# A change to a kernel

A Trainium2 kernel in raw Bass. Each change is traced through the code before it is run; then its result is given, and at the end why.

## The inputs

From the reference program:

~~~python
kernel_name = 'mk_prb_d2_jaxref_r8_3f05f6'
~~~

The reference program's inputs, by name, type and shape:

~~~text
L0_attn_x: float32 [2, 512, 256]
L0_attn_Wq: float32 [128, 256]
L0_attn_Wk: float32 [128, 256]
L0_attn_Wv: float32 [256, 256]
L0_attn_Wo: float32 [256, 256]
L0_ffn_gate_w: float32 [64, 256]
L0_ffn_w1: float32 [64, 176, 256]
L0_ffn_w2: float32 [64, 256, 176]
L0_ffn_w3: float32 [64, 176, 256]
L0_ffn_sw1: float32 [352, 256]
L0_ffn_sw2: float32 [256, 352]
L0_ffn_sw3: float32 [352, 256]
L1_attn_time_maa_k: float32 [1, 1, 256]
L1_attn_time_maa_v: float32 [1, 1, 256]
L1_attn_time_maa_r: float32 [1, 1, 256]
L1_attn_time_maa_g: float32 [1, 1, 256]
L1_attn_time_decay: float32 [32, 1]
L1_attn_time_faaaa: float32 [32, 1]
L1_attn_Wr: float32 [256, 256]
L1_attn_Wk: float32 [256, 256]
L1_attn_Wv: float32 [256, 256]
L1_attn_Wg: float32 [256, 256]
L1_attn_Wo: float32 [256, 256]
L1_attn_gamma: float32 [256]
L1_attn_beta: float32 [256]
L1_ffn_w_fc: float32 [640, 256]
L1_ffn_w_proj: float32 [256, 640]
~~~

## The kernel

This version passes the check below. Parts that the changes do not touch are left out, as marked.

~~~python
import numpy as np
import concourse.bass as bass
from concourse import mybir
from contextlib import ExitStack
F32 = mybir.dt.float32
BF16 = mybir.dt.bfloat16
I32 = mybir.dt.int32
U32 = mybir.dt.uint32
ALU = mybir.AluOpType
ACT = mybir.ActivationFunctionType
AX = mybir.AxisListType.X
P = 128
B, S, D = 2, 512, 256
N = B * S
NT = N // P
TPB = NT // B
DC = D // P
LN_EPS = 1e-5
H0, TOPK, DV = 128, 32, 2
Q4 = P // TOPK
HG = H0 // Q4
PARTS = 3
ROWS = PARTS * PARTS * 2 * Q4
COLS = 1 + 2 * DV
E, INTER, KSEL, CAP = 64, 176, 6, 128
SHARED = 2 * INTER
IC = INTER // 2
SROWS = [128, 128, SHARED - 256]
TAB = D + E
PAD = N + CAP
H1, HN = 32, 8
HH = P // HN
GN_EPS = 1e-5 * 144
FF = 640
FC = FF // P
CONST = {}
# ... lines 37 to 39 left out
NCONST = sum(n for _, n in CONST.values())
# ... lines 41 to 55 left out
def block_kernel(nc, x, consts, w_qk, w_v, w_gate, w_sh13, w_sh2, w_o0, w_13, w_2, maa, td_row, td_col, u_row,
# ... lines 57 to 59 left out
    tok_tab = nc.dram_tensor("tok_tab", (PAD, TAB), F32, kind="Internal").ap()
    val_tab = nc.dram_tensor("val_tab", (N * H0, DV), F32, kind="Internal").ap()
    q_dram = nc.dram_tensor("q_dram", (PARTS, 2 * Q4, B, HG, S), BF16, kind="Internal").ap()
    k_dram = nc.dram_tensor("k_dram", (PARTS, 2, B, H0, TOPK), BF16, kind="Internal").ap()
    routed = [nc.dram_tensor(f"routed{i}", (PAD, D), F32, kind="Internal").ap() for i in range(2)]
    ctx = ExitStack()
    with ctx:
        def sb(name, shape, dt=F32):
            return ctx.enter_context(nc.sbuf_tensor(name, shape, dt))
        def sem(name):
            return ctx.enter_context(nc.semaphore(name))
        xs = sb("xs", [P, NT, D])
        xn = sb("xn", [P, NT, TAB])
# ... lines 73 to 84 left out
        def const(name):
            at, n = CONST[name]
            return cst[:, at:at + n]
        ident = const("ident")
        BIGW = 44000
        big = sb("big", [P, BIGW])
        used = [0]
        def carve(words, rows=P, at=None):
            start = used[0] if at is None else at
            if at is None:
                used[0] += words
            assert start + words <= BIGW, (start, words)
            return big[0:rows, start:start + words]
        def v3(ap, a, n):
            return ap.rearrange("p (a n) -> p a n", a=a)
# ... lines 100 to 129 left out
        sk = carve(B * HG * P // 2, ROWS).bitcast(BF16).rearrange("p (g n) -> p g n", g=B * HG)
        sk_all = carve(B * HG * P // 2, at=sk_at)
        racc = [v3(carve(NT * D, at=sk_at + i * NT * D), NT, D) for i in range(2)]
        ex_at = used[0]
        ex = v3(carve(4 * S), 4, S)
        avT = carve(S)
        sgb = v3(carve(3 * S, at=ex_at), 3, S)
        W13 = DC * 2 * INTER
        ring_at = used[0]
        carve(4 * (W13 + 2 * D))
        w13r = [v3(carve(W13, at=ring_at + r * (W13 + 2 * D)), DC, 2 * INTER) for r in range(4)]
        w2r = [v3(carve(2 * D, IC, at=ring_at + r * (W13 + 2 * D) + W13), 2, D) for r in range(4)]
        q32 = v3(carve(2 * N, at=ring_at), 2, N)
        qrest = v3(carve(2 * N, at=ring_at + 2 * N), 2, N)
        nat_at = used[0]
        carve(NT * D + S + 2 * CAP)
        vnat = v3(carve(NT * D, at=nat_at), NT, D)
        slotk = carve(S, at=nat_at + NT * D)
        slots = carve(CAP, at=nat_at + NT * D + S)
        slotr = carve(CAP, at=nat_at + NT * D + S + CAP)
        qmask = v3(carve(NT * H0), NT, H0)
        hs = v3(carve(3 * N), 3, N)
        sidx = carve(E).bitcast(I32)
        rt8 = v3(carve(NT * 8), NT, 8)
# ... lines 154 to 176 left out
        edrow = carve(H1)
# ... lines 178 to 199 left out
        wmask = carve(H1 * P).rearrange("p (h n) -> p h n", h=H1)
        assert used[0] <= moe_at, (used[0], moe_at)
        PS = [ctx.enter_context(nc.psum_tensor(f"ps{i}", [P, 512], F32)) for i in range(8)]
# ... lines 203 to 225 left out
        s_gate = sem("gates_ready")
# ... lines 227 to 236 left out
        s_qmp = sem("qT_in_psum")
# ... lines 238 to 240 left out
        s_hs = sem("shared_hidden_ready")
        s_tab = sem("token_table_stored")
        s_vtab = sem("value_table_stored")
# ... lines 244 to 248 left out
        s_vg = sem("values_gathered")
# ... lines 250 to 261 left out
        s_sc = [sem(f"routed_added{i}") for i in range(2)]
        s_vpr = sem("values_placed")
        s_lp = sem("attn_logits_in_psum")
# ... lines 265 to 271 left out
        s_racc = sem("routed_loaded")
# ... lines 273 to 281 left out
        s_tsum = sem("thresholds_ready")
# ... lines 283 to 285 left out
        s_wm1 = sem("decay_tables_exp")
# ... lines 287 to 320 left out
        s_o = sem("out_ready")
        s_out = sem("out_stored")
        s_dve = sem("vector_chain")
        NPAIR = 3 * B
        NG = B * 8
        LAST = NG - 1
        oT_at = [(), (0, 1, 2), (3, 4, 5), (6, 7)]
        SLOTS = 4
        UNITS = B * TPB * 2
        block = ctx.enter_context(nc.Block())
        @block.sync
        def _(sp):
            for b in range(B):
# ... lines 334 to 344 left out
            sp.wait_ge(s_fill, 1)
            sp.dma_start(tok_tab[N:PAD, :], zero).then_inc(s_tab, 16)
            sp.wait_ge(s_v, NT)
            sp.dma_start(val_tab.rearrange("(t p h) d -> p t (h d)", p=P, h=H0), vnat).then_inc(s_vtab, 16)
            sp.wait_ge(s_qpart, 2)
            for side in range(2):
                for h4 in range(Q4):
                    for a in range(PARTS):
                        sp.dma_start(q_dram[a, side * Q4 + h4, :, :, :].rearrange("b g n -> g b n"),
                                     qparts[HG * h4:HG * (h4 + 1), side, a, :].rearrange("p (b n) -> p b n", b=B))\
                          .then_inc(s_qst, 16)
            def weights(u, group):
                sp.dma_start(w13r[u].rearrange("p c n -> p (c n)").unsqueeze(1), w13_v[u, :, group, :])\
                  .then_inc(s_wm[u], 16)
                sp.dma_start(w2r[u].rearrange("p c n -> p (c n)").unsqueeze(1), w2_v[u, :, group, :])\
                  .then_inc(s_wm[u], 16)
            w13_v = w_13.rearrange("(g u) p c n -> u p g (c n)", u=SLOTS)
            w2_v = w_2.rearrange("(g u) p c n -> u p g (c n)", u=SLOTS)
            sp.wait_ge(s_qmp, 2)
            for u in range(SLOTS):
                weights(u, slice(0, 1))
            sp.wait_ge(s_gate, 1)
            sp.dma_start(tok_tab[0:N, :].rearrange("(t p) d -> p t d", p=P), xn[:, :, :]).then_inc(s_tab, 16)
            sp.wait_ge(s_dk, 1)
            for b in range(B):
                for side in range(2):
                    n = (2 * b + side) * TOPK
                    sp.dma_start(k_dram[:, side, b, :, :].rearrange("a h j -> h a j"), dkparts[:, :, n:n + TOPK])\
                      .then_inc(s_kst, 16)
            sp.wait_ge(s_kst, 16 * 2 * B)
            sp.wait_ge(s_fill, 2)
            for side in range(2):
                for h4 in range(Q4):
                    for b in range(B):
                        first = side * Q4 + h4
                        sp.dma_start(sk[first:first + 17:8, b * HG:(b + 1) * HG, TOPK * h4:TOPK * (h4 + 1)],
                                     k_dram[:, side, b, HG * h4:HG * (h4 + 1), :]).then_inc(s_skl, 16)
            sp.wait_ge(s_skl, 16 * 2 * Q4 * B)
# ... lines 383 to 387 left out
            def q_rows(group):
                for a in range(PARTS):
                    for ap in range(PARTS):
                        first = (a * PARTS + ap) * 2 * Q4
                        sp.dma_start(qx[first:first + 2 * Q4, :, :].rearrange("r c n -> r (c n)").unsqueeze(1),
                                     q_v[a, :, group, :]).then_inc(s_qxl, 16)
            sp.wait_ge(s_qst, 16 * 2 * PARTS * Q4)
            q_rows(slice(0, 1))
            sp.wait_ge(s_lp, 4)
            q_rows(slice(1, 2))
            def next_weights(g, u, group):
                sp.wait_ge(s_yp, g * SLOTS + (u - SLOTS + 1))
                weights(u, group)
            with sp.Fori(1, E // SLOTS - 1) as g:
                for u in range(SLOTS):
                    next_weights(g, u, bass.ds(g, 1))
                    if u == 1:
                        sp.wait_ge(s_lp, g * 4 + 4)
                        q_rows(bass.ds(g + 1, 1))
            for u in range(SLOTS):
                next_weights(E // SLOTS - 1, u, slice(E // SLOTS - 1, E // SLOTS))
            sp.wait_ge(s_y, E + 1)
            sp.dma_start(w5, w_rkvgo).then_inc(s_w5, 16)
            sp.dma_start(edrow, td_row.partition_broadcast(P)).then_inc(s_l1c, 16)
            sp.dma_start(urow, u_row.partition_broadcast(P)).then_inc(s_l1c, 16)
            sp.dma_start(edcol, td_col).then_inc(s_l1c, 16)
            sp.dma_start(maat, maa).then_inc(s_l1c, 16)
            sp.dma_start(gb[:, 0, :], gamma.partition_broadcast(P)).then_inc(s_gb, 16)
            sp.dma_start(gb[:, 1, :], beta.partition_broadcast(P)).then_inc(s_gb, 16)
            sp.wait_ge(s_lp, NG * 4)
            for i in range(2):
                sp.wait_ge(s_sc[i], 16 * (1 + E // 2))
                sp.dma_start(racc[i], routed[i][0:N, :].rearrange("(t p) d -> p t d", p=P)).then_inc(s_racc, 16)
            for t in range(NT):
                sp.wait_ge(s_o, t + 1)
                sp.dma_start(out_v[:, t, :], xs[:, t, :]).then_inc(s_out, 16)
            sp.wait_ge(s_out, 16 * NT)
        @block.gpsimd
        def _(pool):
# ... lines 427 to 436 left out
            for i in range(2):
                nc.gpsimd.dma_start(routed[i].rearrange("(r p) d -> p r d", p=P),
                                    zero[:, 0:D].rearrange("p (a d) -> p a d", a=1).broadcast_to([P, PAD // P, D]))\
                  .then_inc(s_sc[i], 16)
            def rsqrt(n, half):
                t = slice(half * TPB, (half + 1) * TPB)
                pool.wait_ge(s_var, B * n + half + 1)
                nc.gpsimd.tensor_tensor(rstd[:, 1, t], rstd[:, 0, t], rsm[:, 2, t], ALU.pow).then_inc(s_rstd, 1)
# ... lines 445 to 451 left out
            for side in range(2):
                nc.gpsimd.tensor_tensor(qparts[:, side, 2, :], qrest[:, side, :], qparts[:, side, 1, :], ALU.subtract)\
                  .then_inc(s_qpart, 1)
            def value_gather(n):
                group, rest = divmod(n, 8)
                if n == NV // B:
                    pool.wait_ge(s_vidx, 2)
                side, c = divmod(rest, 4)
                b, g4 = divmod(group, 8)
                col = (2 * b + side) * HG + 4 * g4 + c
                nc.gpsimd.indirect_dma_start(vals[:, group, side, c, :], None, val_tab,
                                             bass.IndirectOffsetOnAxis(ap=vidxT[:, col:col + 1], axis=0))\
                  .then_inc(s_vg if n >= 8 else s_vg0, 16)
            def token_gather(e):
                if e >= SLOTS:
                    pool.wait_ge(s_y, e - SLOTS + 2)
                nc.gpsimd.indirect_dma_start(xe[:, e % SLOTS, :], None, tok_tab,
                                             bass.IndirectOffsetOnAxis(ap=sidx[:, e:e + 1], axis=0))\
                  .then_inc(s_xe[e % SLOTS], 16)
            def routed_add(e):
                pool.wait_ge(s_y, e + 2)
                pool.wait_ge(s_sc[e % 2], 16 * (1 + e // 2))
                nc.gpsimd.indirect_dma_start(routed[e % 2], bass.IndirectOffsetOnAxis(ap=sidx[:, e:e + 1], axis=0),
                                             ye[:, e % 2, :], None, compute_op=ALU.add)\
                  .then_inc(s_sc[e % 2], 16)
            NV = B * 2 * HG
            FIRST = 44
            pool.wait_ge(s_vidx, 1)
            pool.wait_ge(s_vtab, 16)
            done = 0
            while done < FIRST:
                value_gather(done)
                done += 1
            pool.wait_ge(s_sidx, 1)
            pool.wait_ge(s_tab, 32)
            for e in range(3):
                token_gather(e)
            for e in range(E):
                if e + 3 < E:
                    token_gather(e + 3)
                for _ in range(2 if e % 2 else 1):
                    if done < NV:
                        value_gather(done)
                        done += 1
                routed_add(e)
            assert done == NV
            for half in range(B):
                rsqrt(1, half)
            pool.wait_ge(s_wm1, 1)
            nc.gpsimd.affine_select(out=wmask, in_=wmask, compare_op=ALU.is_ge, fill=0.0, base=-1,
                                    pattern=[[0, H1], [1, P]], channel_multiplier=-1).then_inc(s_wmc, 1)
            pool.wait_ge(s_xn, NT + 1)
            nc.gpsimd.memset(kq, 0.0).then_inc(s_wmc, 1)
# ... lines 505 to 514 left out
        def _(act):
            def xnT_copies(base, tiles=range(NT)):
                for t in tiles:
                    act.wait_ge(s_xnTp, base + t + 1)
                    nc.scalar.activation(xnT[:, :, t * P:(t + 1) * P],
                                         PS[t % 2][:, 0:D].rearrange("p (c n) -> p c n", c=DC), ACT.Copy)\
                      .then_inc(s_xnT, 1)
            xnT_copies(0)
            act.wait_ge(s_kp, 1)
            for b in range(B):
                nc.scalar.activation(keys[:, b, 0, :], PS[2 + b][:, ::-1], ACT.Copy)
                nc.scalar.activation(keys[:, b, 1, :], PS[2 + b][:, :], ACT.Copy, scale=-1.0).then_inc(s_keys, 1)
            act.wait_ge(s_qp, 1)
            for b in range(B):
# ... lines 529 to 539 left out
            act.wait_ge(s_lgs, 1)
            nc.scalar.activation(sc[:, :, 0:E], lg, ACT.Exp).then_inc(s_lge, 1)
            for k in range(2):
                act.wait_ge(s_qmp, k + 1)
                nc.scalar.activation(qmask[:, 4 * k:4 * k + 4, :], PS[k][:, :].rearrange("p (t h) -> p t h", t=4),
                                     ACT.Sign).then_inc(s_qm, 1)
# ... lines 546 to 548 left out
            act.wait_ge(s_abs, 1)
            nc.scalar.activation(absd, w_pj1.rearrange("p c n -> p (c n)"), ACT.Abs, accum_out=tsum[:, 1:2])\
              .then_inc(s_abs, 1)
            def shared_tanh(i):
                rows = SROWS[i // B]
                act.wait_ge(s_shp, i + 1)
                if i < 3:
                    nc.scalar.activation(sh1[0:rows, i, :], PS[2 * i][0:rows, :], ACT.Copy)
                    nc.scalar.activation(hs[0:rows, i // B, (i % B) * S:(i % B + 1) * S], PS[2 * i + 1][0:rows, :],
                                         ACT.Copy)
                nc.scalar.activation((sga, sgb)[i // 3][0:rows, i % 3, :], PS[2 * (i % 3)][0:rows, :], ACT.Tanh,
                                     scale=0.5).then_inc(s_sht, 1)
            act.wait_ge(s_skTp, 1)
            nc.scalar.activation(slotk, PS[6][:, :], ACT.Copy).then_inc(s_skT, 1)
# ... lines 563 to 566 left out
            def tokens_in(e, u):
                act.wait_ge(s_xeTp, e + 1)
                nc.scalar.activation(xeT[:, u % 2, :, :], PS[0][:, 0:D].rearrange("p (c n) -> p c n", c=DC),
                                     ACT.Copy).then_inc(s_xeT, 1)
            def tanh(e, u):
                act.wait_ge(s_hp, e + 1)
                nc.scalar.activation(th[:, u % 2, :], PS[1][:, 0:INTER], ACT.Tanh, scale=0.5).then_inc(s_th, 1)
            def scale_out(e, u, free, gate):
                act.wait_ge(s_yp, e + 1)
                act.wait_ge(s_sc[u % 2], free)
                nc.scalar.activation(ye[:, u % 2, :], PS[3][:, 0:D], ACT.Copy, scale=gate).then_inc(s_y, 1)
            def exps(g, u):
                for c in (2 * u, 2 * u + 1):
                    act.wait_ge(s_lp, g * 4 + (c + 1))
                    nc.scalar.activation(ex[:, c, :], PS[4 + c % 2][:, :], ACT.Exp).then_inc(s_ex, 1)
            def place_values(g, group, first=False):
                if first:
                    act.wait_ge(s_vg0, 128)
                else:
                    act.wait_ge(s_vg, (g - 1) * 128 + 128)
                for h4 in range(Q4):
                    r = slice(32 * h4, 32 * h4 + 32)
                    c = COLS * h4 + 1
                    last = nc.scalar.activation(
                        vps[r, :, c:c + 2 * DV].rearrange("p g (s d) -> p s g d", s=2),
                        vals[r, group, :, :, :].rearrange("p k s g d -> p (k s) g d"), ACT.Copy)
                    if first and h4 == 0:
                        last.then_inc(s_y, 1)
                last.then_inc(s_vpr, 1)
            def unit(g, u, gate, group):
                if g is LAST:
                    for t in oT_at[u]:
                        oT_copy(t)
                elif u < 2:
                    exps(g + 1, u)
                if g is not LAST or u + 1 < SLOTS:
                    tanh(g * SLOTS + (u + 1), u + 1)
                if g is not LAST and u == 1:
                    place_values(g + 1, group)
                if g is not LAST or u + 2 < SLOTS:
                    tokens_in(g * SLOTS + (u + 2), u)
                scale_out(g * SLOTS + u, u, g * 32 + 16 * (1 + u // 2), gate)
            def oT_copy(t):
                act.wait_ge(s_oTp, t + 1)
                nc.scalar.activation(oT[:, :, t * P:(t + 1) * P],
                                     PS[6 + t % 2][:, 0:D].rearrange("p (c n) -> p c n", c=DC),
                                     ACT.Copy).then_inc(s_oT, 1)
            act.wait_ge(s_fill, 5)
            gates = xe[:, :, D:TAB].rearrange("p r (g u) -> p r u g", u=SLOTS)
            tokens_in(0, 0)
            tanh(0, 0)
            exps(0, 0)
            exps(0, 1)
            place_values(0, slice(0, 1), first=True)
            tokens_in(1, 1)
            with act.Fori(0, LAST) as g:
                for u in range(SLOTS):
                    unit(g, u, gates[:, u, u, bass.ds(g, 1)], bass.ds(g + 1, 1))
            for u in range(SLOTS):
                unit(LAST, u, gates[:, u, u, LAST:NG], None)
            act.wait_ge(s_l1c, 64)
            nc.scalar.activation(edrow, edrow, ACT.Exp).then_inc(s_ed, 1)
            nc.scalar.activation(edcol, edcol, ACT.Exp).then_inc(s_ed, 1)
            act.wait_ge(s_edn, 1)
            nc.scalar.activation(kdec, edrow, ACT.Exp, scale=const("jdec")).then_inc(s_kdec, 1)
            nc.scalar.activation(wall, edcol, ACT.Exp, scale=float(P))
            for f in range(2):
                nc.scalar.activation(wb[:, f, :], const("steps"), ACT.Exp, scale=edcol[:, f:f + 1])
            for b in range(B):
                xnT_copies(NT, range(b * TPB, (b + 1) * TPB))
                for f in range(FC):
                    i = b * FC + f
                    act.wait_ge(s_ffp, i + 1)
                    nc.scalar.activation(hf[:, f, b * S:(b + 1) * S], PS[2 + i % 6][:, :], ACT.Relu).then_inc(s_relu, 1)
                    if b:
                        for h in range(f * 7, min(f * 7 + 7, H1)):
                            last = nc.scalar.activation(wmask[:, h, :], const("pdist"), ACT.Exp, scale=edrow[:, h:h + 1])
            last.then_inc(s_wm1, 1)
            act.wait_ge(s_wmc, 2)
            for i in range(4):
                f, n = divmod(i, 2)
                act.wait_ge(s_kTp, i + 1)
                for q in range(4):
                    r = slice(32 * q, 32 * q + 32)
# ... lines 651 to 663 left out
            for t in range(NT):
                act.wait_ge(s_gp, t + 1)
                nc.scalar.activation(gn[:, t, :], PS[t % 4][:, 0:D], ACT.Tanh, scale=0.5).then_inc(s_gt, 1)
            for t in range(NT):
                for f in range(2):
# ... lines 669 to 683 left out
        def _(dve):
            steps = [0]
            def note(ins):
                steps[0] += 1
                ins.then_inc(s_dve, 1)
            def settle():
                dve.wait_ge(s_dve, steps[0])
            def link(ins):
                note(ins)
                settle()
            def wide(ap, *shape):
                return ap.broadcast_to([P, *shape])
            def tiles_of(half):
                return range(half * TPB, (half + 1) * TPB)
            def ln_stats(half):
                for t in tiles_of(half):
                    note(nc.vector.bn_stats(stats[:, t, :], xs[:, t, :]))
                settle()
                for t in tiles_of(half):
                    note(nc.vector.bn_aggr(mv[:, t, :], stats[:, t, :]))
                settle()
                tiles = slice(half * TPB, (half + 1) * TPB)
                nc.vector.tensor_scalar(rstd[:, 0, tiles], mv[:, tiles, 1], LN_EPS, None, ALU.add).then_inc(s_var, 1)
            def ln_apply(n, half):
                dve.wait_ge(s_rstd, B * n + half + 1)
                for t in tiles_of(half):
                    nc.vector.tensor_scalar(xn[:, t, 0:D], xs[:, t, :], mv[:, t, 0:1], rstd[:, 1, t:t + 1],
                                            ALU.subtract, ALU.mult).then_inc(s_xn, 1)
# ... lines 712 to 719 left out
            def router_shift():
                dve.wait_ge(s_lgp, 1)
                note(nc.vector.memset(sc[:, :, E:E + 2], -1.0))
                link(nc.vector.tensor_reduce(rsm[:, 0, :], lp, AX, ALU.max))
                nc.vector.tensor_tensor(lg, lp, rsm[:, 0, :].unsqueeze(2).broadcast_to([P, NT, E]), ALU.subtract)\
                  .then_inc(s_lgs, 1)
# ... lines 726 to 751 left out
            def split(src, parts):
                link(nc.vector.tensor_copy(parts[0], src))
                link(nc.vector.tensor_tensor(src, src, parts[0], ALU.subtract))
                link(nc.vector.tensor_copy(parts[1], src))
                return nc.vector.tensor_tensor(parts[2], src, parts[1], ALU.subtract)
# ... lines 757 to 774 left out
            ins.then_inc(s_skey, 1)
            nc.vector.tensor_tensor(xn[:, :, D:TAB], lg, sc[:, :, 0:E], ALU.mult).then_inc(s_gate, 1)
            dve.wait_ge(s_skT, 1)
            for r in range(CAP // 8):
# ... lines 779 to 785 left out
            link(nc.vector.tensor_scalar(nat_tmp[:, 1, :], PS[6][:, 0:E], 0.0, None, ALU.is_equal))
            link(nc.vector.tensor_tensor(nat_tmp[:, 1, :], PS[6][:, P + E:2 * P], nat_tmp[:, 1, :], ALU.mult))
            link(nc.vector.tensor_tensor(key, PS[6][:, 0:E], nat_tmp[:, 1, :], ALU.add))
            link(nc.vector.tensor_scalar(nat_tmp[:, 1, :], key, 0.0, const("slot"), ALU.is_equal, ALU.mult))
            link(nc.vector.tensor_scalar(key, key, -1.0, float(N), ALU.mult, ALU.add))
            nc.vector.tensor_tensor(sidx, key, nat_tmp[:, 1, :], ALU.add).then_inc(s_sidx, 1)
            for i in range(NPAIR):
                rows, k = SROWS[i // B], 2 * (i % 3)
                h = hs[0:rows, i // B, (i % B) * S:(i % B + 1) * S]
                dve.wait_ge(s_sht, i + 1)
                if i < 3:
                    g = sga[0:rows, i, :]
                    link(nc.vector.scalar_tensor_tensor(g, g, 1.0, sh1[0:rows, i, :], ALU.add, ALU.mult))
                    nc.vector.scalar_tensor_tensor(h, g, 0.5, h, ALU.mult, ALU.mult).then_inc(s_hs, 1)
                else:
                    link(nc.vector.scalar_tensor_tensor(h, sgb[0:rows, i - 3, :], 1.0, PS[k][0:rows, :],
                                                        ALU.add, ALU.mult))
                    nc.vector.scalar_tensor_tensor(h, h, 0.5, PS[k + 1][0:rows, :], ALU.mult, ALU.mult)\
                      .then_inc(s_hs, 1)
            dve.wait_ge(s_absp, 1)
            link(nc.vector.tensor_scalar(tsum[:, 2:4], PS[7][:, 0:2], 1.0 / (FF * D), 1e-5, ALU.mult, ALU.max))
            link(nc.vector.tensor_scalar(tsum[:, 4:6], tsum[:, 2:4], 0.7, None, ALU.mult))
            link(nc.vector.tensor_scalar(tsum[:, 6:8], tsum[:, 4:6], -1.0, None, ALU.mult))
            nc.vector.tensor_scalar(tsum[:, 2:4], tsum[:, 2:4], -1.0, None, ALU.mult).then_inc(s_tsum, 1)
            dve.wait_ge(s_tsum, 1)
            def hidden(e, u):
                dve.wait_ge(s_th, e + 1)
                nc.vector.scalar_tensor_tensor(ge[:, u % 2, :], th[:, u % 2, :], 1.0, PS[1][:, 0:INTER],
                                               ALU.add, ALU.mult).then_inc(s_ge, 1)
                dve.wait_ge(s_ge, e + 1)
                nc.vector.scalar_tensor_tensor(hm[:, u % 2, :], ge[:, u % 2, :], 0.5,
                                               PS[1][:, INTER:2 * INTER], ALU.mult, ALU.mult).then_inc(s_hm, 1)
            def hidden_T(e, u):
                dve.wait_ge(s_hTp, e + 1)
                nc.vector.tensor_copy(heT[:, u % 2, :, :], PS[2][0:IC, 0:2 * P].rearrange("p (c n) -> p c n", c=2))\
                  .then_inc(s_hT, 1)
            def out_copy(g):
                dve.wait_ge(s_av, g + 1)
                nc.vector.tensor_copy(avT, PS[6][:, :]).then_inc(s_avT, 1)
            NORM = 9
            def normalise(b, g, k):
                dve.wait_ge(s_natp, g + 1)
                tiles = slice(b * TPB, (b + 1) * TPB)
                nat = PS[7][:, :].rearrange("p (t c m) -> p t c m", t=TPB, c=4)
                def part(i):
                    return nat[:, :, :, i:i + 3 * COLS + 1:COLS]
                def of_group(ap):
                    return ap.rearrange("p t (a g c) -> p t g c a", a=Q4, c=4)[:, tiles, k, :, :]\
                             .rearrange("p t g c a -> p t (g c) a")
                sel = of_group(qmask)
                o = [of_group(onat[:, :, d::DV]) for d in range(DV)]
                w, w_top, w_bottom, w_more = [den[:, i] for i in range(4)]
                V = nc.vector
                for step, (make, settled) in enumerate((
                        (lambda: V.reciprocal(w, part(0)), 0),
                        (lambda: V.tensor_tensor(w_top, w, sel, ALU.mult), 1),
                        (lambda: V.tensor_tensor(w_bottom, w, w_top, ALU.subtract), 2),
                        (lambda: V.tensor_tensor(o[0], part(1), w_top, ALU.mult), 2),
                        (lambda: V.tensor_tensor(o[1], part(2), w_top, ALU.mult), 2),
                        (lambda: V.tensor_tensor(w, part(3), w_bottom, ALU.mult), 3),
                        (lambda: V.tensor_tensor(w_more, part(4), w_bottom, ALU.mult), 3),
                        (lambda: V.tensor_tensor(o[0], o[0], w, ALU.add), 6),
                        (lambda: V.tensor_tensor(o[1], o[1], w_more, ALU.add), 7))):
                    if settled:
                        dve.wait_ge(s_nrm, g * NORM + settled)
                    make().then_inc(s_nrm, 1)
            ff_w = [w.rearrange("p c n -> p (c n)").rearrange("p (k n) -> p k n", k=8) for w in (w_fc1, w_pj1)]
            def ternary(b, g, col):
                w = ff_w[b][:, col, :].rearrange("p k n -> p (k n)")
                for step, make in enumerate((
                        lambda: nc.vector.tensor_scalar(tern_t, w, tsum[:, 4 + b:5 + b], None, ALU.is_gt),
                        lambda: nc.vector.scalar_tensor_tensor(tern_t, w, tsum[:, 6 + b:7 + b], tern_t,
                                                               ALU.is_lt, ALU.subtract),
                        lambda: nc.vector.scalar_tensor_tensor(tern_t, tern_t, tsum[:, 2 + b:3 + b], w,
                                                               ALU.mult, ALU.subtract),
                        lambda: nc.vector.tensor_tensor(w, tern_t, w, ALU.add))):
                    make().then_inc(s_tern, 1)
                    dve.wait_ge(s_tern, g * 4 + (step + 1))
            def x1_add(t):
                dve.wait_ge(s_x1p, t + 1)
                nc.vector.tensor_tensor(xs[:, t, :], PS[4 + t % 2][:, 0:D], xs[:, t, :], ALU.add).then_inc(s_x1, 1)
            def group(g, b, k):
                for u in range(SLOTS):
                    hidden_T(g * SLOTS + u, u)
                    if g is not LAST and u == 2:
                        out_copy(g + 1)
                    if g is not LAST or u + 1 < SLOTS:
                        hidden(g * SLOTS + (u + 1), u + 1)
                    if u == 0:
                        normalise(b, g, k)
                    if u == 1:
                        ternary(b, g, k)
            hidden(0, 0)
            out_copy(0)
            with dve.Fori(0, 8) as k:
                group(k, 0, bass.ds(k, 1))
            with dve.Fori(0, 7) as k:
                group(k + 8, 1, bass.ds(k, 1))
            group(LAST, 1, slice(7, 8))
            def routed_adds(half):
                tiles = slice(half * TPB, (half + 1) * TPB)
                for i in range(2):
                    link(nc.vector.tensor_tensor(xs[:, tiles, :], xs[:, tiles, :], racc[i][:, tiles, :], ALU.add))
            for t in range(TPB + 2):
                x1_add(t)
            dve.wait_ge(s_x1, TPB + 2)
            dve.wait_ge(s_racc, 32)
            routed_adds(0)
            ln_stats(0)
            for t in range(TPB + 2, NT):
                x1_add(t)
            dve.wait_ge(s_x1, NT)
            routed_adds(1)
            ln_apply(1, 0)
            ln_stats(1)
            ln_apply(1, 1)
            dve.wait_ge(s_ed, 2)
            note(nc.vector.tensor_scalar(edrow, edrow, 1e30, -1.0, ALU.min, ALU.mult))
            nc.vector.tensor_scalar(edcol, edcol, 1e30, -1.0, ALU.min, ALU.mult).then_inc(s_edn, 1)
            def square(i):
                dve.wait_ge(s_relu, i + 1)
                h = hf[:, i % FC, (i // FC) * S:(i // FC + 1) * S]
                nc.vector.tensor_tensor(h, h, h, ALU.mult).then_inc(s_sq, 1)
# ... lines 909 to 917 left out
            def mixture(k):
                for c in range(DC):
                    ins = nc.vector.scalar_tensor_tensor(mix[:, k % 2, c * N:(c + 1) * N], dif[:, c, :],
                                                         maat[:, 2 * k + c:2 * k + c + 1], xnT[:, c, :],
                                                         ALU.mult, ALU.add)
                    if c < DC - 1:
                        note(ins)
                ins.then_inc(s_mix, 1)
# ... lines 926 to 960 left out
            def state_update(u):
                f = u % 2
                dve.wait_ge(s_kvp, (u // 8) * 6 + u % 8 + 1)
                link(nc.vector.tensor_tensor(kvt, PS[6][:, 0:P], const("heads"), ALU.mult))
                nc.vector.scalar_tensor_tensor(state[:, f, :], state[:, f, :], wall[:, f:f + 1], kvt,
                                               ALU.mult, ALU.add).then_inc(s_st, 1)
# ... lines 967 to 1025 left out
        def _(pe):
            def product(o, pairs):
                for n, (w, m) in enumerate(pairs):
                    last = nc.tensor.matmul(o, w, m, start=(n == 0), stop=(n == len(pairs) - 1))
                return last
            def transposes(src, bank, done):
                for c in range(DC):
                    last = nc.tensor.transpose(bank[:, c * P:(c + 1) * P], src[:, c * P:(c + 1) * P], ident)
                last.then_inc(done, 1)
            def xn_transposes(base, tiles=range(NT)):
                for t in tiles:
                    pe.wait_ge(s_xn, base + t + 1)
                    if base + t >= 2:
                        pe.wait_ge(s_xnT, base + t - 1)
                    transposes(xn[:, t, 0:D], PS[t % 2], s_xnTp)
            def tok(t):
                return slice(t * P, (t + 1) * P)
            def half(b):
                return slice(b * S, (b + 1) * S)
# ... lines 1045 to 1073 left out
            def shared_up(i):
                rows, c0 = SROWS[i // B], P * (i // B)
                if i >= 3:
                    pe.wait_ge(s_sht, i - 2)
                for k in range(2):
                    last = product(PS[2 * (i % 3) + k][0:rows, :],
                                   [(wsh13[:, c, k * SHARED + c0:k * SHARED + c0 + rows], xnT[:, c, half(i % B)])
                                    for c in range(DC)])
                last.then_inc(s_shp, 1)
# ... lines 1083 to 1095 left out
            def tokens_T(u, gathered):
                pe.wait_ge(s_xe[u % SLOTS], gathered)
                transposes(xe[:, u % SLOTS, 0:D], PS[0], s_xeTp)
            def up(e, u, loaded):
                pe.wait_ge(s_wm[u % SLOTS], loaded)
                pe.wait_ge(s_xeT, e + 1)
                product(PS[1][:, 0:2 * INTER],
                        [(xeT[:, u % 2, c, :], w13r[u % SLOTS][:, c, :]) for c in range(DC)]).then_inc(s_hp, 1)
            def hidden_T(e, u):
                pe.wait_ge(s_hm, e + 1)
                for c in range(2):
                    last = nc.tensor.transpose(PS[2][0:IC, c * P:(c + 1) * P],
                                               hm[:, u % 2, c * IC:(c + 1) * IC], ident)
                last.then_inc(s_hTp, 1)
            def down(e, u):
                pe.wait_ge(s_hT, e + 1)
                product(PS[3][:, 0:D], [(heT[:, u % 2, c, :], w2r[u % SLOTS][:, c, :]) for c in range(2)])\
                    .then_inc(s_yp, 1)
            sk_v = sk.rearrange("p (g c) n -> p c g n", c=4)
            def logits(g, c, group):
                if c == 0:
                    pe.wait_ge(s_qxl, g * (16 * PARTS * PARTS) + 16 * PARTS * PARTS)
                if c >= 2:
                    pe.wait_ge(s_ex, g * 4 + (c - 1))
                nc.tensor.matmul(PS[4 + c % 2][:, :], sk_v[:, c, group, :].rearrange("p g n -> p (g n)"), qx[:, c, :],
                                 start=True, stop=True).then_inc(s_lp, 1)
            def weighted(g):
                pe.wait_ge(s_vpr, g + 1)
                pe.wait_ge(s_ex, g * 4 + 4)
                for c in range(4):
                    last = nc.tensor.matmul(PS[6][32 * c:32 * c + 32, :], vps[:, c, :], ex[:, c, :],
                                            start=True, stop=True, skip_group_check=True)
                last.then_inc(s_av, 1)
            def to_natural(g):
                pe.wait_ge(s_avT, g + 1)
                for t in range(TPB):
                    last = nc.tensor.transpose(PS[7][:, tok(t)], avT[:, tok(t)], ident)
                last.then_inc(s_natp, 1)
            def oT_transposes(t):
                if t == 0:
                    pe.wait_ge(s_nrm, 9 * NG)
                if t >= 2:
                    pe.wait_ge(s_oT, t - 1)
                transposes(onat[:, t, :], PS[6 + t % 2], s_oTp)
            def x1_product(t):
                pe.wait_ge(s_oT, t + 1)
                if t >= 2:
                    pe.wait_ge(s_x1, t - 1)
                product(PS[4 + t % 2][:, 0:D],
                        [(oT[:, c, tok(t)], wo0[:, c, :]) for c in range(DC)] +
                        [(hs[0:SROWS[c], c, tok(t)], wsh2[0:SROWS[c], c, :]) for c in range(3)]).then_inc(s_x1p, 1)
            def unit(g, u, group):
                e = g * SLOTS + u
                if g is not LAST or u + 1 < SLOTS:
                    tokens_T(u + 1, g * 16 + 16 * (1 + (u + 1) // SLOTS))
                if g is LAST:
                    for t in oT_at[u]:
                        oT_transposes(t)
                    if u == 3:
                        pe.wait_ge(s_wo0, 16)
                        x1_product(0)
                        x1_product(1)
                elif u < 2:
                    logits(g + 1, 2 * u, group)
                    logits(g + 1, 2 * u + 1, group)
                elif u == 2:
                    weighted(g + 1)
                else:
                    to_natural(g + 1)
                hidden_T(e, u)
                if g is not LAST or u + 1 < SLOTS:
                    up(g * SLOTS + (u + 1), u + 1, g * 32 + 32 * (1 + (u + 1) // SLOTS))
                pe.wait_ge(s_y, e + 1)
                down(e, u)
            pe.wait_ge(s_tsum, 1)
            tokens_T(0, 16)
            up(0, 0, 32)
            pe.wait_ge(s_skl, 16 * (2 * Q4 * B + PARTS - 1))
            for c in range(4):
                logits(0, c, slice(0, 1))
            weighted(0)
            to_natural(0)
            with pe.Fori(0, LAST) as g:
                for u in range(SLOTS):
                    unit(g, u, bass.ds(g + 1, 1))
            for u in range(SLOTS):
                unit(LAST, u, None)
            for t in range(2, NT):
                x1_product(t)
            for b in range(B):
                xn_transposes(NT, range(b * TPB, (b + 1) * TPB))
                pe.wait_ge(s_xnT, NT + (b + 1) * TPB)
                if b == 0:
                    pe.wait_ge(s_y, E + 1)
                    pe.wait_ge(s_x1, NT)
                    pe.wait_ge(s_tern, 4 * NG)
                for f in range(FC):
                    i = b * FC + f
# ... lines 1194 to 1198 left out
            def mixed(k, c, cols):
                return mix[:, k % 2, c * N + cols.start:c * N + cols.stop]
            def project_T(k, w, bank_free, done):
                for i in range(4):
                    f, n = divmod(i, 2)
                    bank_free(i)
                    product(PS[i][:, :], [(w5[:, w, c, f * P:(f + 1) * P], mixed(k, c, half(n))) for c in range(DC)])\
                        .then_inc(done, 1)
            def project(k, w, bank, bank_free, done):
                for t in range(NT):
                    bank_free(t)
                    product(PS[bank + t % 4][:, 0:D], [(mixed(k, c, tok(t)), w5[:, w, c, :]) for c in range(DC)])\
                        .then_inc(done, 1)
            pe.wait_ge(s_w5, 16)
            pe.wait_ge(s_relu, 2 * FC)
# ... lines 1214 to 1224 left out
            def v_bank(t):
                pe.wait_ge(s_x2, min(t + 5, NT))
                if t >= 4:
                    pe.wait_ge(s_v1, t - 3)
            pe.wait_ge(s_mix, 3)
            project(2, 2, 4, v_bank, s_v1p)
            def g_bank(t):
                if t < 4:
                    pe.wait_ge(s_rq, t + 1)
                    pe.wait_ge(s_rw, t + 1)
                else:
                    pe.wait_ge(s_g, t - 3)
            pe.wait_ge(s_mix, 4)
            project(3, 3, 0, g_bank, s_gp)
            def scores(u):
                t, f = divmod(u, 2)
                for q in range(4):
                    a = 4 * u + q
                    if a >= 4:
                        pe.wait_ge(s_a1, a - 3)
                    nc.tensor.matmul(PS[q][:, :], kq[:, f, q, tok(t)], rq[:, f, :, tok(t)], start=True, stop=True)\
                      .then_inc(s_a1p, 1)
# ... lines 1247 to 1263 left out
            def state_product(u):
                t, f = divmod(u, 2)
                b, g = divmod(t, TPB)
                if g < TPB - 1:
                    n = 6 * b + 2 * g + f
                    if n:
                        pe.wait_ge(s_st, n + b + (1 if n % 6 else 0))
                    nc.tensor.matmul(PS[6][:, 0:P], kn[:, t, f * P:(f + 1) * P], vn[:, t, f * P:(f + 1) * P],
                                     start=True, stop=True).then_inc(s_kvp, 1)
            def y_natural(t):
                pe.wait_ge(s_yT, 2 * t + 2)
                if t >= 1:
                    pe.wait_ge(s_yn, t)
                for f in range(2):
                    last = nc.tensor.transpose(PS[7][:, f * P:(f + 1) * P], yTs[:, f, 0:P], ident)
                last.then_inc(s_ynp, 1)
# ... lines 1280 to 1308 left out
def kernel(**inputs):
# ... lines 1310 to 1312 left out
    def chunks(w):
        c = w.shape[0] // P
        return np.ascontiguousarray(w.reshape(c, P, w.shape[1]).transpose(1, 0, 2))
# ... lines 1316 to 1343 left out
    args = [nc.dram_tensor(k, v.shape, mybir.dt.from_np(v.dtype), kind="ExternalInput").ap() for k, v in arrays.items()]
    out = nc.dram_tensor("out", (B, S, D), F32, kind="ExternalOutput").ap()
# ... lines 1346 to 1349 left out
~~~

## The check

Each version is built for the chip and then run in the instruction-level simulator with its race detector on. The run must end, and the outputs must be finite and agree with the reference within bounds. A version can fail by a data race, a semaphore race, a deadlock, NaN or inf, wrong values, a read of memory that it has not written, or a refusal by the build. The simulator fills memory that was never written with NaN and refuses most reads of bytes that still belong to an earlier tile.

## Change 1, to the kernel above

~~~diff
--- before.py
+++ after.py
@@ -133,7 +133,6 @@
         ex_at = used[0]
         ex = v3(carve(4 * S), 4, S)
         avT = carve(S)
-        sgb = v3(carve(3 * S, at=ex_at), 3, S)
         W13 = DC * 2 * INTER
         ring_at = used[0]
         carve(4 * (W13 + 2 * D))
@@ -144,6 +143,7 @@
         nat_at = used[0]
         carve(NT * D + S + 2 * CAP)
         vnat = v3(carve(NT * D, at=nat_at), NT, D)
+        sgb = v3(carve(3 * S, at=nat_at), 3, S)
         slotk = carve(S, at=nat_at + NT * D)
         slots = carve(CAP, at=nat_at + NT * D + S)
         slotr = carve(CAP, at=nat_at + NT * D + S + CAP)
@@ -324,6 +324,7 @@
         NPAIR = 3 * B
         NG = B * 8
         LAST = NG - 1
+        x1_at = [(), (), (0,), (1, 2, 3)]
         oT_at = [(), (0, 1, 2), (3, 4, 5), (6, 7)]
         SLOTS = 4
         UNITS = B * TPB * 2
@@ -360,11 +361,6 @@
                   .then_inc(s_wm[u], 16)
             w13_v = w_13.rearrange("(g u) p c n -> u p g (c n)", u=SLOTS)
             w2_v = w_2.rearrange("(g u) p c n -> u p g (c n)", u=SLOTS)
-            sp.wait_ge(s_qmp, 2)
-            for u in range(SLOTS):
-                weights(u, slice(0, 1))
-            sp.wait_ge(s_gate, 1)
-            sp.dma_start(tok_tab[0:N, :].rearrange("(t p) d -> p t d", p=P), xn[:, :, :]).then_inc(s_tab, 16)
             sp.wait_ge(s_dk, 1)
             for b in range(B):
                 for side in range(2):
@@ -373,6 +369,8 @@
                       .then_inc(s_kst, 16)
             sp.wait_ge(s_kst, 16 * 2 * B)
             sp.wait_ge(s_fill, 2)
+            sp.wait_ge(s_gate, 1)
+            sp.dma_start(tok_tab[0:N, :].rearrange("(t p) d -> p t d", p=P), xn[:, :, :]).then_inc(s_tab, 16)
             for side in range(2):
                 for h4 in range(Q4):
                     for b in range(B):
@@ -393,6 +391,9 @@
                                      q_v[a, :, group, :]).then_inc(s_qxl, 16)
             sp.wait_ge(s_qst, 16 * 2 * PARTS * Q4)
             q_rows(slice(0, 1))
+            sp.wait_ge(s_qmp, 2)
+            for u in range(SLOTS):
+                weights(u, slice(0, 1))
             sp.wait_ge(s_lp, 4)
             q_rows(slice(1, 2))
             def next_weights(g, u, group):
@@ -406,6 +407,10 @@
                         q_rows(bass.ds(g + 1, 1))
             for u in range(SLOTS):
                 next_weights(E // SLOTS - 1, u, slice(E // SLOTS - 1, E // SLOTS))
+            sp.wait_ge(s_lp, NG * 4)
+            for i in range(2):
+                sp.wait_ge(s_sc[i], 16 * (1 + E // 2))
+                sp.dma_start(racc[i], routed[i][0:N, :].rearrange("(t p) d -> p t d", p=P)).then_inc(s_racc, 16)
             sp.wait_ge(s_y, E + 1)
             sp.dma_start(w5, w_rkvgo).then_inc(s_w5, 16)
             sp.dma_start(edrow, td_row.partition_broadcast(P)).then_inc(s_l1c, 16)
@@ -414,10 +419,6 @@
             sp.dma_start(maat, maa).then_inc(s_l1c, 16)
             sp.dma_start(gb[:, 0, :], gamma.partition_broadcast(P)).then_inc(s_gb, 16)
             sp.dma_start(gb[:, 1, :], beta.partition_broadcast(P)).then_inc(s_gb, 16)
-            sp.wait_ge(s_lp, NG * 4)
-            for i in range(2):
-                sp.wait_ge(s_sc[i], 16 * (1 + E // 2))
-                sp.dma_start(racc[i], routed[i][0:N, :].rearrange("(t p) d -> p t d", p=P)).then_inc(s_racc, 16)
             for t in range(NT):
                 sp.wait_ge(s_o, t + 1)
                 sp.dma_start(out_v[:, t, :], xs[:, t, :]).then_inc(s_out, 16)
@@ -475,7 +476,7 @@
                                              ye[:, e % 2, :], None, compute_op=ALU.add)\
                   .then_inc(s_sc[e % 2], 16)
             NV = B * 2 * HG
-            FIRST = 44
+            FIRST, SECOND = 44, 62
             pool.wait_ge(s_vidx, 1)
             pool.wait_ge(s_vtab, 16)
             done = 0
@@ -486,10 +487,13 @@
             pool.wait_ge(s_tab, 32)
             for e in range(3):
                 token_gather(e)
+            while done < SECOND:
+                value_gather(done)
+                done += 1
             for e in range(E):
                 if e + 3 < E:
                     token_gather(e + 3)
-                for _ in range(2 if e % 2 else 1):
+                for _ in range(2 if e % 4 == 1 else 1):
                     if done < NV:
                         value_gather(done)
                         done += 1
@@ -552,6 +556,8 @@
             def shared_tanh(i):
                 rows = SROWS[i // B]
                 act.wait_ge(s_shp, i + 1)
+                if i == 3:
+                    act.wait_ge(s_vtab, 16)
                 if i < 3:
                     nc.scalar.activation(sh1[0:rows, i, :], PS[2 * i][0:rows, :], ACT.Copy)
                     nc.scalar.activation(hs[0:rows, i // B, (i % B) * S:(i % B + 1) * S], PS[2 * i + 1][0:rows, :],
@@ -613,11 +619,11 @@
                                      ACT.Copy).then_inc(s_oT, 1)
             act.wait_ge(s_fill, 5)
             gates = xe[:, :, D:TAB].rearrange("p r (g u) -> p r u g", u=SLOTS)
+            place_values(0, slice(0, 1), first=True)
+            exps(0, 0)
+            exps(0, 1)
             tokens_in(0, 0)
             tanh(0, 0)
-            exps(0, 0)
-            exps(0, 1)
-            place_values(0, slice(0, 1), first=True)
             tokens_in(1, 1)
             with act.Fori(0, LAST) as g:
                 for u in range(SLOTS):
@@ -638,10 +644,10 @@
                     i = b * FC + f
                     act.wait_ge(s_ffp, i + 1)
                     nc.scalar.activation(hf[:, f, b * S:(b + 1) * S], PS[2 + i % 6][:, :], ACT.Relu).then_inc(s_relu, 1)
-                    if b:
-                        for h in range(f * 7, min(f * 7 + 7, H1)):
-                            last = nc.scalar.activation(wmask[:, h, :], const("pdist"), ACT.Exp, scale=edrow[:, h:h + 1])
-            last.then_inc(s_wm1, 1)
+                    for h in range(4 * i, min(4 * i + 4, H1)):
+                        last = nc.scalar.activation(wmask[:, h, :], const("pdist"), ACT.Exp, scale=edrow[:, h:h + 1])
+                        if h == H1 - 1:
+                            last.then_inc(s_wm1, 1)
             act.wait_ge(s_wmc, 2)
             for i in range(4):
                 f, n = divmod(i, 2)
@@ -789,7 +795,7 @@
             link(nc.vector.tensor_scalar(nat_tmp[:, 1, :], key, 0.0, const("slot"), ALU.is_equal, ALU.mult))
             link(nc.vector.tensor_scalar(key, key, -1.0, float(N), ALU.mult, ALU.add))
             nc.vector.tensor_tensor(sidx, key, nat_tmp[:, 1, :], ALU.add).then_inc(s_sidx, 1)
-            for i in range(NPAIR):
+            def shared_hidden(i):
                 rows, k = SROWS[i // B], 2 * (i % 3)
                 h = hs[0:rows, i // B, (i % B) * S:(i % B + 1) * S]
                 dve.wait_ge(s_sht, i + 1)
@@ -802,12 +808,16 @@
                                                         ALU.add, ALU.mult))
                     nc.vector.scalar_tensor_tensor(h, h, 0.5, PS[k + 1][0:rows, :], ALU.mult, ALU.mult)\
                       .then_inc(s_hs, 1)
+            for i in range(3, NPAIR):
+                shared_hidden(i)
             dve.wait_ge(s_absp, 1)
             link(nc.vector.tensor_scalar(tsum[:, 2:4], PS[7][:, 0:2], 1.0 / (FF * D), 1e-5, ALU.mult, ALU.max))
             link(nc.vector.tensor_scalar(tsum[:, 4:6], tsum[:, 2:4], 0.7, None, ALU.mult))
             link(nc.vector.tensor_scalar(tsum[:, 6:8], tsum[:, 4:6], -1.0, None, ALU.mult))
             nc.vector.tensor_scalar(tsum[:, 2:4], tsum[:, 2:4], -1.0, None, ALU.mult).then_inc(s_tsum, 1)
             dve.wait_ge(s_tsum, 1)
+            for i in range(3):
+                shared_hidden(i)
             def hidden(e, u):
                 dve.wait_ge(s_th, e + 1)
                 nc.vector.scalar_tensor_tensor(ge[:, u % 2, :], th[:, u % 2, :], 1.0, PS[1][:, 0:INTER],
@@ -866,6 +876,9 @@
                 nc.vector.tensor_tensor(xs[:, t, :], PS[4 + t % 2][:, 0:D], xs[:, t, :], ALU.add).then_inc(s_x1, 1)
             def group(g, b, k):
                 for u in range(SLOTS):
+                    if g is LAST and u == 3:
+                        for t in range(3):
+                            x1_add(t)
                     hidden_T(g * SLOTS + u, u)
                     if g is not LAST and u == 2:
                         out_copy(g + 1)
@@ -875,8 +888,8 @@
                         normalise(b, g, k)
                     if u == 1:
                         ternary(b, g, k)
+            out_copy(0)
             hidden(0, 0)
-            out_copy(0)
             with dve.Fori(0, 8) as k:
                 group(k, 0, bass.ds(k, 1))
             with dve.Fori(0, 7) as k:
@@ -886,7 +899,7 @@
                 tiles = slice(half * TPB, (half + 1) * TPB)
                 for i in range(2):
                     link(nc.vector.tensor_tensor(xs[:, tiles, :], xs[:, tiles, :], racc[i][:, tiles, :], ALU.add))
-            for t in range(TPB + 2):
+            for t in range(3, TPB + 2):
                 x1_add(t)
             dve.wait_ge(s_x1, TPB + 2)
             dve.wait_ge(s_racc, 32)
@@ -895,8 +908,8 @@
             for t in range(TPB + 2, NT):
                 x1_add(t)
             dve.wait_ge(s_x1, NT)
+            ln_apply(1, 0)
             routed_adds(1)
-            ln_apply(1, 0)
             ln_stats(1)
             ln_apply(1, 1)
             dve.wait_ge(s_ed, 2)
@@ -1151,10 +1164,10 @@
                 if g is LAST:
                     for t in oT_at[u]:
                         oT_transposes(t)
-                    if u == 3:
+                    if u == 2:
                         pe.wait_ge(s_wo0, 16)
-                        x1_product(0)
-                        x1_product(1)
+                    for t in x1_at[u]:
+                        x1_product(t)
                 elif u < 2:
                     logits(g + 1, 2 * u, group)
                     logits(g + 1, 2 * u + 1, group)
@@ -1167,20 +1180,21 @@
                     up(g * SLOTS + (u + 1), u + 1, g * 32 + 32 * (1 + (u + 1) // SLOTS))
                 pe.wait_ge(s_y, e + 1)
                 down(e, u)
-            pe.wait_ge(s_tsum, 1)
-            tokens_T(0, 16)
-            up(0, 0, 32)
+            pe.wait_ge(s_hs, 3)
             pe.wait_ge(s_skl, 16 * (2 * Q4 * B + PARTS - 1))
             for c in range(4):
                 logits(0, c, slice(0, 1))
+            tokens_T(0, 16)
             weighted(0)
+            up(0, 0, 32)
+            pe.wait_ge(s_tsum, 1)
             to_natural(0)
             with pe.Fori(0, LAST) as g:
                 for u in range(SLOTS):
                     unit(g, u, bass.ds(g + 1, 1))
             for u in range(SLOTS):
                 unit(LAST, u, None)
-            for t in range(2, NT):
+            for t in range(4, NT):
                 x1_product(t)
             for b in range(B):
                 xn_transposes(NT, range(b * TPB, (b + 1) * TPB))
~~~

### Trace

1. Hunks in order.
 - `sgb`: from `at=ex_at` to `at=nat_at`, over `vnat`.
 - `x1_at` is new.
 - SP: first weights (`s_qmp`) go after `q_rows(slice(0, 1))`; the `tok_tab` store (`s_gate`) goes after `s_kst`/`s_fill`; the `racc` loads go before `wait_ge(s_y, E + 1)`.
 - Pool: 62 gathers first, then fewer per expert.
 - DVE: shared hidden order 3,4,5, thresholds, 0,1,2; `out_copy(0)` before `hidden(0, 0)`; three `x1_add` inside `group(LAST)`; `ln_apply(1, 0)` before `routed_adds(1)`.
 - PE: `s_hs >= 3` replaces the leading `s_tsum` wait; prologue reordered; x1 products 0..3 inside the last group.

2. Does `sgb` fit and who else uses the bytes? 3*512 = 1536 words; `vnat` has 8*256 = 2048, and `slotk` starts at `nat_at + NT * D`, so no overlap with it. `vnat` is read by the store that increments `s_vtab`; ACT waits `s_vtab, 16` at i = 3, before the first `sgb` write. That closes the write-after-read. SP issues that store after `s_v, NT`; the producer of `s_v` is left out, as is the placement of `nat_tmp`.

3. SP reordering. Ring weights overwrite `q32` and `qrest`. `wait_ge(s_qmp, 2)` still precedes them, and `s_qpart, 2` was passed earlier. The `tok_tab` store still follows `s_gate`. Could delaying it close a cycle? SP now first passes `s_dk`, `s_kst` and `s_fill`. In the earlier order the gate was awaited ahead of the key stores, so the gate needs none of SP's key loads, and `s_dk`, `s_kst` and `s_fill` need nothing that waits for `s_tab`. No cycle. The loss of the `s_qmp` wait ahead of the `sk` and `qx` loads matters only if those bytes alias something read or written up to `s_qmp`; the `qx` definition is left out.

4. PE prologue banks. Logits write PS[4], PS[5]; `tokens_T` PS[0]; `up` PS[1]; `weighted` PS[6]. Pair 3 reads PS[0], PS[1]; pair 4 PS[2], PS[3]; pair 5 PS[4], PS[5]. DVE runs 3, 4, 5 first, so `s_hs` at 3 means exactly these reads ended. The PS[6] reads for `sidx` stand earlier on DVE, whose queue the Trainium skill describes as strict FIFO, so they are covered. PS[7] is read by `tsum[:, 2:4]`; its new writer, `to_natural(0)`, sits after `pe.wait_ge(s_tsum, 1)`. Pairs 0..2 use only `sga`, `sh1`, `hs`, no PSUM. Closed for the banks.

5. Are the late `hs` pairs ready when PE reads them? x1 products follow `s_oT`, which follows `s_nrm, 9 * NG`, produced by DVE well after `shared_hidden(2)`. Closed. ACT may now write `ex`, `vps`, `xeT` or `th` while DVE still reads `sga` and `sh1`; `sgb` has left `ex`, but where `sga` lies is left out.

6. Prologue cycle? ACT: `place_values` needs `s_vg0` 128, the first 8 gathers, issued before `s_sidx`. `exps(0,0)` needs `s_lp` 1, 2. PE logits c=2 waits `s_ex` 1, c=3 waits 2: supplied. PE `tokens_T(0)`, then `weighted` with `s_vpr` 1, `s_ex` 4: both come before ACT's `tokens_in(0)`. `up(0)` waits `s_xeT` 1 and `s_wm` 32; SP issues weights before `s_lp, 4`. `to_natural(0)` waits `s_avT` 1; DVE runs `out_copy(0)` first. `hidden(0)` gets `s_th` after `up`. It advances. `tokens_T(1)` follows `up(0)`, which waited for ACT's read of PS[0].

7. Pool counts. NV = 128. Loop total: 64 + 16 = 80, and 66 are needed, so `done == NV`. `place_values(g+1)` in unit u=1 needs 8(g+2) gathers before `scale_out(4g+1)`. Issued before `routed_add(4g+1)` blocks: 62 + 5g + 3. g=0: 65 against 16; g=7: 100 against 72; g=14: 128 (capped) against 128. Gather 64 now waits `s_vidx, 2` at e=1 instead of about e=13; no printed loop body increments `s_vidx`, so it comes from the code ahead of the loops. No deadlock.

8. Last group. PE u=2: transposes 3..5, then `x1_product(0)` with `s_oT` 1, into PS[4]; the last logits there were read before `weighted(15)`, which waited `s_ex` 64. u=3: transposes 6, 7 wait `s_oT` 5, 6, given by ACT's u=2 copies. Products 1 (`s_oT` 2), 2 (`s_x1` 1), 3 (`s_oT` 4, `s_x1` 2). DVE at u=3 runs `x1_add(0..2)` before `hidden_T(63)`; add 0 needs `s_x1p` 1, made at u=2; add 1 needs product 1; product 2 needs only add 0; product 3 needs add 1. PE `hidden_T(63)` needs `s_hm` 64, which DVE issues at u=2. No cycle. Product 4 waits `s_x1` 3, so PS[4] is free. `s_wo0` is now waited one unit earlier; its issuer is left out, but no printed late SP line issues it.

9. `racc` over `sk`: 2*2048 words equal `sk`'s 4096. Its load waits `s_lp` at 64, so all `sk` reads ended, and each `s_sc` at 16*33. For i=1 that implies expert 63 is scaled, so the following `s_y` wait adds nothing. DVE waits `s_racc, 32` before both add groups.

10. `ln_apply(1, 0)` reads tiles 0..3, `routed_adds(1)` writes 4..7; `mv` was settled, `rstd` is awaited through `s_rstd` 3. `ln_stats(1)` follows linked adds. Good.

11. Could the early `wmask` write meet racc reads or an unfinished `edrow`? PE can now start transposing after `ln_apply(1, 0)`, before `routed_adds(1)` ends. But ACT passes `act.wait_ge(s_edn, 1)` before `xnT_copies(NT, ...)`, and DVE makes `s_edn` after `ln_apply(1, 1)`. So every `wmask` and `hf` write follows both adds, and `edrow` is final. PE also waited `s_x1, NT` before the feed-forward. Columns: i=0 writes h 0..3, i=4 16..19, i=7 28..31 with the single `s_wm1` increment; i=8, 9 are empty ranges. Pool's `affine_select` waits for it.

12. Weighing. Every printed dependency is met, and no schedule shown blocks. The riskiest new access is ACT's `sgb` write over `vnat`, closed by `act.wait_ge(s_vtab, 16)`; next is PE's early use of banks 0..6, closed by `pe.wait_ge(s_hs, 3)` with the new pair order. The residue is aliasing in left-out layout lines (`sga`, `nat_tmp`, `wmask`), which would show as a data race. The forecast is a pass.

Verdict before the run: it passes the check (chance of passing: 77 in 100).

### Result

The version passed the check.

## Why change 1 passed

A near version failed with a semaphore race:

~~~text
SemaphoreRace: Activation (I-4139) waits for semaphore $147 values_gathered >= 1664, which can be met by Pool (I-1077) (incremented it to 1664) and also by Pool (I-1104) (incremented it to 1712): on hardware the wait may pass after either.
~~~

From that version to this one:

~~~diff
--- before.py
+++ after.py
@@ -477,5 +477,5 @@
                   .then_inc(s_sc[e % 2], 16)
             NV = B * 2 * HG
-            FIRST, SECOND = 44, 58
+            FIRST, SECOND = 44, 62
             pool.wait_ge(s_vidx, 1)
             pool.wait_ge(s_vtab, 16)
@@ -494,5 +494,5 @@
                 if e + 3 < E:
                     token_gather(e + 3)
-                for _ in range(2 if e % 8 == 1 else 1):
+                for _ in range(2 if e % 4 == 1 else 1):
                     if done < NV:
                         value_gather(done)
~~~

It could most easily have broken at ACT's `act.wait_ge(s_vg, (g - 1) * 128 + 128)`. All gathers after the first 8 share `s_vg`, and several are in flight at once. The rule behind the message: unless completions that the waiter already has meet the wait, a gather's increment that the wait did not count must be ordered after the wait, or after the increments that the wait counted.

The named wait, 1664, is `place_values(13)` in unit g=12, u=1, and needs 112 gathers in all. By then ACT depends on `token_gather(50)` through `s_xeTp` and on `routed_add(46)` through `s_sc`; both are issued after the value gathers of Pool iteration 46. In the near version 58 + 47 + 6 = 111 gathers precede them, one short, and 115 are issued by iteration 49. 115 gathers make 107*16 = 1712, the message's second value.

Here `FIRST, SECOND = 44, 62` and `e % 4 == 1` give 62 + 47 + 12 = 121, so gather 112 lies behind a completion ACT already has. At g=13 it is 126 against 120; at g=14 all 128 are issued.

That the checker orders the completions of Pool's DMAs this way is likely, inferred from these counts. It does not order their data in general: within one ring a later packet's write comes after an earlier packet's read, but not after an earlier write, and nothing is ordered across engines. The Trainium skill's DMA page supports it for gpsimd DMAs: all 16 engines post, each after its earlier writes. It also warns against sharing one semaphore between DMAs in flight.

On a chip. No chip run of this version is shown, and a pass in the simulator leaves that open.

The trace in hindsight. The forecast was right.

Step 7 came closest. Its counts hold (65, 100, capped 128), but they ask only whether enough gathers are issued before `routed_add(4g+1)` blocks. Whether later gathers could meet the same `s_vg` wait was never asked, so the main risk stayed open and step 12 ranked `sgb` first instead.

By the same count the near version has 119 gathers against 120 at g=13, so it would also block there (not run).

Steps 2, 3, 5 and 8 left `nat_tmp`, `qx`, `sga` and the `s_wo0` issuer to lines left out. The pass settles those doubts for the checker only.

To carry over. When gathers in flight share one semaphore and their issue rate changes, count for each wait whose uncounted increments are not all ordered after it, or after the increments it counted, how many gathers precede a later Pool DMA completion the waiter already holds, not only how many are issued before it would block.
